# A change to a kernel

A Trainium2 kernel in raw Bass. Each change is traced through the code before it is run; then its result is given, and at the end why.

## The inputs

From the reference program:

~~~python
kernel_name = 'mk_recurrent_d1_jaxref_r4_818ee7'
_drawn_inputs = setup_inputs
def setup_inputs(seed: int=0):
    np.random.seed(seed)
    _w = jnp.asarray
    def _L0_attn_setup():
        import jax, jax.numpy as jnp
        import numpy as np
        THETA_BASE = 10000.0
        def _rope_tables(head_dim, seq_len):
            inv_freq = 1.0 / THETA_BASE ** (jnp.arange(0, head_dim, 2, dtype=jnp.float32) / head_dim)
            pos = jnp.arange(seq_len, dtype=jnp.float32)
            angles = pos[:, None] * inv_freq[None, :]
            angles = jnp.concatenate([angles, angles], axis=1)
            return (jnp.cos(angles), jnp.sin(angles))
        def _apply_rope(x, cos, sin):
            hd = x.shape[-1]
            x1, x2 = (x[..., :hd // 2], x[..., hd // 2:])
            rotated = jnp.concatenate([-x2, x1], axis=-1)
            return x * cos + rotated * sin
        key = jax.random.key(seed)
        ks = jax.random.split(key, 5)
        b, s, d = (2, 512, 256)
        x = jax.random.normal(ks[0], (b, s, d), dtype=jnp.float32)
        scale = 1.0 / np.sqrt(d)
        W_q = jax.random.normal(ks[1], (d, d), dtype=jnp.float32) * scale
        W_k = jax.random.normal(ks[2], (d, d), dtype=jnp.float32) * scale
        W_v = jax.random.normal(ks[3], (d, d), dtype=jnp.float32) * scale
        W_o = jax.random.normal(ks[4], (d, d), dtype=jnp.float32) * scale
        return {'x': x, 'W_q': W_q, 'W_k': W_k, 'W_v': W_v, 'W_o': W_o}
    _L0_attn_in = _L0_attn_setup()
    def _L0_ffn_setup():
        import jax, jax.numpy as jnp
        import numpy as np
        DIM = 256
        MLP_MULT = 4
        NUM_EXPERTS = 8
        EXPERT_HIDDEN = MLP_MULT * DIM // NUM_EXPERTS
        key = jax.random.key(seed)
        k_x, k_r, k_fc, k_pj = jax.random.split(key, 4)
        x = jax.random.normal(k_x, (4, 1024, DIM), dtype=jnp.float32)
        w_router = jax.random.normal(k_r, (NUM_EXPERTS, DIM), dtype=jnp.float32) * (1.0 / np.sqrt(DIM))
        w_fc = jax.random.normal(k_fc, (NUM_EXPERTS, EXPERT_HIDDEN, DIM), dtype=jnp.float32) * (1.0 / np.sqrt(DIM))
        w_proj = jax.random.normal(k_pj, (NUM_EXPERTS, DIM, EXPERT_HIDDEN), dtype=jnp.float32) * (1.0 / np.sqrt(EXPERT_HIDDEN))
        return {'x': x, 'w_router': w_router, 'w_fc': w_fc, 'w_proj': w_proj}
    _L0_ffn_in = _L0_ffn_setup()
    _d = {'L0_attn_x': _L0_attn_in['x'], 'L0_attn_W_q': _L0_attn_in['W_q'], 'L0_attn_W_k': _L0_attn_in['W_k'], 'L0_attn_W_v': _L0_attn_in['W_v'], 'L0_attn_W_o': _L0_attn_in['W_o'], 'L0_ffn_w_router': _L0_ffn_in['w_router'], 'L0_ffn_w_fc': _L0_ffn_in['w_fc'], 'L0_ffn_w_proj': _L0_ffn_in['w_proj']}
    _x0 = _d['L0_attn_x']
    _d['L0_attn_x'] = jax.random.normal(jax.random.fold_in(jax.random.key(seed), 1), (16, 1024, 256), dtype=_x0.dtype)
    del _x0
    return _d
def setup_inputs(seed=0):
    import zlib
    import numpy as np
    out = dict(_drawn_inputs(seed))
    spreads = {}
    factors = {}
    for name, (base, spread) in spreads.items():
        noise = np.random.default_rng([zlib.crc32(name.encode()), seed]).standard_normal(out[name].shape)
        drawn = base * np.exp(spread * noise) if base else spread * noise
        out[name] = jnp.asarray(drawn.astype(out[name].dtype))
    for name, factor in factors.items():
        out[name] = (out[name] * factor).astype(out[name].dtype)
    return out
~~~

## The kernel

This version passes the check below. Parts that the changes do not touch are left out, as marked.

~~~python
from contextlib import ExitStack
import numpy as np
import concourse.bass as bass
from concourse import mybir
F32 = mybir.dt.float32
BF16 = mybir.dt.bfloat16
F32R = mybir.dt.float32r
U32 = mybir.dt.uint32
ALU = mybir.AluOpType
ACT = mybir.ActivationFunctionType
P = 128
B, S, D = 16, 1024, 256
H, HD = 16, 16
E, HID = 8, 128
EPS = 1e-5
GH = 4
NG = H // GH
GW = GH * HD
TOK = 512
SUB = TOK // P
NT = B * S // TOK
TPB = S // TOK
DC = D // P
PARTS = 3
SLOT_Q = (0, 0, 0, 1, 1, 2)
SLOT_K = (0, 1, 2, 0, 1, 0)
KS = len(SLOT_Q) * HD
VW = 2 * HD
LOWEST = -3.0e38
NB = S // P
def project_phase(nc, ctx, x, w_all, w_fc, w_proj, rope, expert_ids, parts_dram, v_dram, ffn_dram):
    def sb(name, shape, dt=F32):
        return ctx.enter_context(nc.sbuf_tensor(name, shape, dt))
    def bank(name):
        return ctx.enter_context(nc.psum_tensor(name, [P, 512], F32))
    def sem(name):
        return ctx.enter_context(nc.semaphore(name))
    NQKV = w_all.shape[1]
# ... lines 39 to 71 left out
    W_RAW = (w_all_raw[:], w_fc_raw, w_proj_raw)
    W_HL = (w_all_hl, w_fc_hl, w_proj_hl)
# ... lines 74 to 119 left out
    F_ITEMS = DC + E
    M_ITEMS = 1 + E
    LN_OPS = 2 * SUB + 1
    RSTD_AT = 3
    ROUTE_OPS = 4
    W_ALL_CUT, W_FC_CUT, W_PROJ_CUT = 1, 2, 3
    CONSTS_LN = 2
    CONSTS = 6
    HI_DVE = [e for e in range(E - 3) if e % 2 == 0]
    HI_ACT = [e for e in range(E) if e not in HI_DVE]
    QKV_ORDER = [(what, s) for s in range(SUB) for what in ("vr", "qk")]
    def wait_high(eng, t, e):
        done, by = (hT_hi_dve, HI_DVE) if e in HI_DVE else (hT_hi_act, HI_ACT)
        eng.wait_ge(done, len(by) * t + by.index(e) + 1)
    def tiles(eng, body):
        for u in range(TPB):
            body(u, 0, u, u == 0, False)
        with eng.Fori(1, B - 1) as b:
            for u in range(TPB):
                body(b * TPB + u, b, u, False, False)
        for u in range(TPB):
            body((B - 1) * TPB + u, B - 1, u, False, True)
    block = ctx.enter_context(nc.Block())
    @block.sync
    def _(sp):
        def load_x(t, u):
            sp.dma_start(x_sb[:, u], x[t].rearrange("(s p) d -> p s d", p=P)).then_inc(x_loaded[u], 16)
# ... lines 147 to 169 left out
        sp.wait_ge(ffn_stored, 16 * NT)
    @block.gpsimd
    def _(pool):
        def rstd_of(t):
            pool.wait_ge(ln_chain, LN_OPS * (t + 1))
            if not (isinstance(t, int) and t == 0):
                pool.wait_ge(xn_ready, SUB * t)
            nc.gpsimd.tensor_tensor(rstd[:], var_eps[:], minus_half[:], ALU.pow).then_inc(rstd_ready, 1)
        def diagonal(m):
            nc.gpsimd.affine_select(out=m[:], in_=m[:], compare_op=ALU.not_equal, fill=1.0, base=0,
                                    pattern=[[-1, P]], channel_multiplier=1).then_inc(consts_ready, 1)
        nc.gpsimd.memset(ident[:], 0.0).then_inc(consts_zeroed, 1)
        nc.gpsimd.memset(minus_half[:], -0.5).then_inc(consts_ready, 1)
        pool.wait_ge(consts_zeroed, 1)
        diagonal(ident)
        pool.wait_ge(consts_ready, CONSTS_LN)
        rstd_of(0)
        nc.gpsimd.memset(ident_h[:], 0.0).then_inc(consts_zeroed, 1)
        nc.gpsimd.memset(pick[:], 1.0).then_inc(consts_zeroed, 1)
        nc.gpsimd.memset(v_sb[:], 0.0).then_inc(consts_zeroed, 1)
        nc.gpsimd.memset(onehotT[:], 0.0).then_inc(consts_ready, 1)
        pool.wait_ge(consts_zeroed, 4)
        diagonal(ident_h)
        ones = v_sb[:].rearrange("p g s (h c) -> p (g s h) c", h=GH)[:, :, HD:HD + 1]
        nc.gpsimd.memset(ones, 1.0).then_inc(consts_ready, 1)
        nc.gpsimd.affine_select(out=pick[:], in_=pick[:], compare_op=ALU.is_equal, fill=0.0, base=0,
                                pattern=[[-1, E], [0, HID]], channel_multiplier=1).then_inc(consts_ready, 1)
        def tile(t, b, u, first, last_seq):
            for s in range(SUB):
                pool.wait_ge(qk_used, SUB * t + s + 1)
                if first and s == 0:
                    pool.wait_ge(w_lo_cut, W_FC_CUT)
                if s == 0 and not first:
                    pool.wait_ge(qkT_ready, SUB * t)
                nc.gpsimd.tensor_tensor(roped[:, s, :], rope_c[:, s % 2, :], rope_s[:, s % 2, :],
                                        ALU.add).then_inc(roped_ready, 1)
            for e in range(E):
                wait_high(pool, t, e)
                if e == 0 and not first:
                    pool.wait_ge(o_ready, 2 * t)
                nc.gpsimd.tensor_tensor(hT_hl[1][:, e, :], square[:, e % 4, :], hT_hl[0][:, e, :].bitcast(F32),
                                        ALU.subtract).then_inc(hT_lo_ready, 1)
                if e == RSTD_AT and not (last_seq and u == 1):
                    rstd_of(t + 1)
            for s in range(SUB):
                pool.wait_ge(part2_done, SUB * t + s + 1)
                nc.gpsimd.tensor_tensor(parts[:, :, 2, s * P:(s + 1) * P],
                                        rest[:, s % 2].rearrange("p (b t) -> p b t", b=4),
                                        parts[:, :, 1, s * P:(s + 1) * P],
                                        ALU.subtract).then_inc(part3_done, 1)
        tiles(pool, tile)
    @block.scalar
    def _(act):
        def xT_hi(t):
            for c in range(DC):
                act.wait_ge(f_ready, F_ITEMS * t + c + 1)
                nc.scalar.activation(xT_hl[0][:, c, :], ps_f[c][:], ACT.Copy).then_inc(xT_hi_ready, 1)
        def w_hi(n):
            act.wait_ge(w_loaded[n], 16)
            nc.scalar.activation(W_HL[n][0][:], W_RAW[n], ACT.Copy).then_inc(w_hi_cut, 1)
# ... lines 230 to 249 left out
            def square_of(e):
                act.wait_ge(leaky_ready, E * t + e + 1)
                if first and e == 0:
                    act.wait_ge(w_lo_cut, W_PROJ_CUT)
                if not (first and e < 4):
                    act.wait_ge(hT_lo_ready, E * t + e - 3)
                nc.scalar.activation(square[:, e % 4, :], leaky[:, e % 4, :], ACT.Square).then_inc(squared, 1)
                if e in HI_ACT:
                    if e == HI_ACT[0] and not first:
                        act.wait_ge(o_ready, 2 * t)
                    nc.scalar.activation(hT_hl[0][:, e, :], leaky[:, e % 4, :],
                                         ACT.Square).then_inc(hT_hi_act, 1)
# ... lines 262 to 270 left out
            def two_parts(s):
                act.wait_ge(qkT_ready, SUB * t + s + 1)
                if s == 0 and not first:
                    act.wait_ge(parts_stored, 64 * t)
                nc.scalar.activation(parts[:, :, 0, s * P:(s + 1) * P],
                                     ps_m[:].rearrange("p (b t) -> p b t", b=4), ACT.Copy).then_inc(part1_done, 1)
                act.wait_ge(rest_ready, SUB * t + s + 1)
                nc.scalar.activation(parts[:, :, 1, s * P:(s + 1) * P],
                                     rest[:, s % 2].rearrange("p (b t) -> p b t", b=4),
                                     ACT.Copy).then_inc(part2_done, 1)
            def copy_ffn(i):
                act.wait_ge(o_ready, 2 * t + i + 1)
                if i == 0 and not first:
                    act.wait_ge(ffn_stored, 16 * t)
                nc.scalar.activation(ffn[:, i::2, :], ps_o[i][:].rearrange("p (a d) -> p a d", a=2),
                                     ACT.Copy).then_inc(o_used, 1)
# ... lines 287 to 296 left out
    def _(dve):
        def ln_stats(t, b, u):
            dve.wait_ge(x_loaded[u], 16 * (b + 1))
            for s in range(SUB):
                nc.vector.bn_stats(stats[:, s, :], x_sb[:, u, s, :]).then_inc(ln_chain, 1)
        def ln_aggregate(t, s):
            dve.wait_ge(ln_chain, LN_OPS * t + s + 1)
            dve.nop(nofuse=True)
            nc.vector.bn_aggr(mv[:, s, :], stats[:, s, :]).then_inc(ln_chain, 1)
        def ln_variance(t):
            dve.wait_ge(ln_chain, LN_OPS * t + 2 * SUB)
            nc.vector.tensor_scalar_add(var_eps[:], mv[:, :, 1], EPS).then_inc(ln_chain, 1)
        def ln_apply(t, u):
            dve.wait_ge(rstd_ready, t + 1)
            if not (isinstance(t, int) and t == 0):
                dve.wait_ge(f_ready, F_ITEMS * (t - 1) + DC)
            for s in range(SUB):
                nc.vector.tensor_scalar(xn[:, s, :], x_sb[:, u, s, :], mv[:, s, 0:1], rstd[:, s:s + 1],
                                        ALU.subtract, ALU.mult).then_inc(xn_ready, 1)
        def xT_lo(t):
            for c in range(DC):
                dve.wait_ge(xT_hi_ready, DC * t + c + 1)
                nc.vector.tensor_tensor(xT_hl[1][:, c, :], ps_f[c][:], xT_hl[0][:, c, :].bitcast(F32),
                                        ALU.subtract).then_inc(f_used, 1)
# ... lines 321 to 325 left out
        def w_lo(n):
            dve.wait_ge(w_loaded[n], 16)
            dve.wait_ge(w_hi_cut, n + 1)
            nc.vector.tensor_tensor(W_HL[n][1][:], W_RAW[n], W_HL[n][0][:].bitcast(F32),
                                    ALU.subtract).then_inc(w_lo_cut, 1)
# ... lines 331 to 335 left out
        def groups(ap):
            return ap.rearrange("p (a g c) -> p a g c", a=2, g=NG)
        def table(which, j, lo, hi):
            return rope_sb[:, j, which, :, lo:hi].unsqueeze(2).broadcast_to((P, 2, NG, hi - lo))
        HALF = GW // 2
# ... lines 341 to 354 left out
            def rope_parts(s):
                j = u * SUB + s
                dve.wait_ge(qk_ready, SUB * t + s + 1)
                if not (first and s < 2):
                    dve.wait_ge(roped_ready, SUB * t + s - 1)
                qk = groups(ps_qk[s % 2][:])
                rs = groups(rope_s[:, s % 2, :])
                nc.vector.tensor_tensor(groups(rope_c[:, s % 2, :]), qk, table(0, j, 0, GW), ALU.mult)
                nc.vector.tensor_tensor(rs[:, :, :, 0:HALF], qk[:, :, :, HALF:GW],
                                        table(1, j, 0, HALF), ALU.mult)
                nc.vector.tensor_tensor(rs[:, :, :, HALF:GW], qk[:, :, :, 0:HALF],
                                        table(1, j, HALF, GW), ALU.mult).then_inc(qk_used, 1)
# ... lines 367 to 407 left out
    def _(pe):
        def transpose_xn(t):
            pe.wait_ge(xn_ready, SUB * (t + 1))
            for c in range(DC):
                if not (isinstance(t, int) and t == 0):
                    pe.wait_ge(f_used, F_ITEMS * t - E + 4 + c + 1)
                for s in range(SUB):
                    mm = nc.tensor.transpose(ps_f[c][:, s * P:(s + 1) * P], xn[:, s, c * P:(c + 1) * P], ident[:])
                mm.then_inc(f_ready, 1)
        PASSES = [(c, i, j) for c in range(DC) for i, j in ((0, 0), (0, 1), (1, 0))]
        def three_passes(out, lhs, rhs, part=slice(None)):
            for c, i, j in PASSES[part]:
                mm = nc.tensor.matmul(out, lhs(i, c), rhs(j, c), start=((c, i, j) == PASSES[0]),
                                      stop=((c, i, j) == PASSES[-1]))
            return mm
# ... lines 423 to 428 left out
                def x_part(i, c):
                    return xT_hl[i][:, c, s * P:(s + 1) * P]
# ... lines 431 to 440 left out
            def hidden(e, part):
                if e in (2, 3) and part.start == 0:
                    pe.wait_ge(qk_used, SUB * t + SUB - 2 + e - 1)
                if e >= 4 and part.start == 0:
                    pe.wait_ge(f_used, F_ITEMS * t + DC + e - 3)
                mm = three_passes(ps_h[e % 4][:], lambda i, c: w_fc_hl[i][:, c, e * HID:(e + 1) * HID],
                                  lambda j, c: xT_hl[j][:, c, :], part)
                if part.stop == len(PASSES):
                    mm.then_inc(f_ready, 1)
            def spread_mask(e):
                pe.wait_ge(m_used, M_ITEMS * t + 1 + e)
                nc.tensor.matmul(ps_m[:], pick[:, e, :], onehotT[:], start=True, stop=True).then_inc(m_ready, 1)
# ... lines 453 to 475 left out
            def transpose_qk(s):
                pe.wait_ge(roped_ready, SUB * t + s + 1)
                if s == 0:
                    pe.wait_ge(m_used, M_ITEMS * (t + 1))
                else:
                    pe.wait_ge(rest_ready, SUB * t + s)
                for blk in range(4):
                    mm = nc.tensor.transpose(ps_m[:, blk * P:(blk + 1) * P], roped[:, s, blk * P:(blk + 1) * P],
                                             ident[:])
                mm.then_inc(qkT_ready, 1)
            def project_high(s, e):
                if s == 0:
                    wait_high(pe, t, e)
                for j in range(2):
                    nc.tensor.matmul(ps_o[s % 2][:, (s // 2) * D:(s // 2 + 1) * D],
                                     hT_hl[0][:, e, s * P:(s + 1) * P], w_proj_hl[j][:, e, :],
                                     start=(e == 0 and j == 0), stop=False)
            def project_low(s):
                for e in range(E):
                    if s == 0:
                        pe.wait_ge(hT_lo_ready, E * t + e + 1)
                    mm = nc.tensor.matmul(ps_o[s % 2][:, (s // 2) * D:(s // 2 + 1) * D],
                                          hT_hl[1][:, e, s * P:(s + 1) * P], w_proj_hl[0][:, e, :],
                                          start=False, stop=(e == E - 1))
                if s >= 2:
                    mm.then_inc(o_ready, 1)
# ... lines 502 to 519 left out
                for e in range(E):
                    project_high(s, e)
                transpose_qk(s)
                project_low(s)
        tiles(pe, tile)
def attention_phase(nc, ctx, parts_dram, v_dram, ctx_dram):
    def sb(name, shape, dt=F32):
        return ctx.enter_context(nc.sbuf_tensor(name, shape, dt))
    def bank(name, width=512):
        return ctx.enter_context(nc.psum_tensor(name, [P, width], F32))
    def sem(name):
        return ctx.enter_context(nc.semaphore(name))
    N = B * NG
    RING = NG
    KM = KS + PARTS
    HALVES = S // 512
    IB = 512 // P
    q_st = [sb(f"q_st{r}", [KM, HALVES, GH * 512], BF16) for r in range(RING)]
    k_st = [sb(f"k_st{r}", [KM, HALVES, GH * 512], BF16) for r in range(RING)]
    v_st = [sb(f"v_st{r}", [P, NB, GH * VW]) for r in range(RING)]
    mask = sb("mask", [P, S])
    dump = sb("dump", [P, 2, S], BF16)
    ident_f = sb("ident_f", [P, P])
    ident_b = sb("ident_b", [P, P], BF16)
    row_max = sb("row_max", [P, HALVES, GH * IB])
    max_parts = sb("max_parts", [P, HALVES, PARTS, GH * IB], BF16)
    max_rest = sb("max_rest", [P, HALVES, GH * IB])
    max_T = sb("max_T", [PARTS * GH * IB, HALVES, P], BF16)
    PB = 3
    probs = sb("probs", [P, PB, GH, 512])
    ctx_raw = sb("ctx_raw", [P, HALVES, 512])
    inv_sum = sb("inv_sum", [P, HALVES, IB * GH])
    ctx_out = sb("ctx_out", [P, HALVES, IB, GW])
    RB = 4
    ps_rows = bank("ps_rows", RB * 512)
    CB = 3
    ps_cols = [bank(f"ps_cols{i}") for i in range(CB)]
    ps_ctx = bank("ps_ctx")
    a_consts = sem("a_consts")
    a_zeroed = sem("a_zeroed")
    ones_set = sem("ones_set")
    operands_loaded = [sem(f"operands_loaded{r}") for r in range(RING)]
    slot_ready = sem("slot_ready")
    slot_done = sem("slot_done")
    max_chain = sem("max_chain")
    max_loaded = [sem(f"max_loaded{c}") for c in range(HALVES)]
    cols_ready = sem("cols_ready")
    exp_done = sem("exp_done")
    masked = sem("masked")
    pv_done = sem("pv_done")
    ctx_copied = sem("ctx_copied")
    inv_ready = sem("inv_ready")
    ctx_stored = [sem(f"ctx_stored{c}") for c in range(HALVES)]
    STEPS = []
    for c in range(HALVES):
        for j in range(IB * (c + 1)):
            q0 = max(P * j, 512 * c)
            STEPS.append((c, j, q0, 512 * (c + 1) - q0, len([s for s in STEPS if s[5]]), q0 == P * j))
    NS = len(STEPS)
    HALF_END = [IB, NS]
    N_DIAG = NB
    ITEMS = [(i, h) for c in range(HALVES) for i in range(IB * (c + 1) - 1, IB * c - 1, -1) for h in range(GH)]
    NI = len(ITEMS)
    MAX_OPS = 4
    MAX1_STEP, CTX1_STEP, CTX0_STEP, MAX0_STEP = 1, 3, 7, 7
    FIXED = 50
    total_cols = GH * sum(s[3] + FIXED for s in STEPS)
    total_rows = sum((i + 1) * P + FIXED for i, _ in ITEMS)
    AFTER = []
    done_cols = done_rows = at = 0
    for st in STEPS:
        for h in range(GH):
            done_cols += st[3] + FIXED
            out = []
            while at < NI and done_rows + ((ITEMS[at][0] + 1) * P + FIXED) // 2 <= total_rows * done_cols / total_cols:
                out.append(at)
                done_rows += (ITEMS[at][0] + 1) * P + FIXED
                at += 1
            AFTER.append(out)
    assert at == NI
    HALF_ITEMS = NI // 2
    SMALL = {("max", 1): MAX1_STEP, ("ctx", 1): CTX1_STEP, ("ctx", 0): CTX0_STEP, ("max", 0): MAX0_STEP}
    def slots(first, last):
        out = []
        for k in range(NS):
            for h in range(GH):
                if not last:
                    out += [(k, h, ("row", t)) for t in AFTER[GH * k + h]]
            for what, step in SMALL.items():
                if step == k and not (what == ("ctx", 1) and first) and not (what == ("max", 0) and last):
                    out.append((k, GH - 1, what))
        return out
    PRE = NI + 1
    PER = NI + len(SMALL)
    def base(n):
        return PRE if isinstance(n, int) and n == 0 else PRE - 1 + PER * n
    def kind(n):
        return isinstance(n, int) and n == 0, isinstance(n, int) and n == N - 1
    def number(n, what):
        return base(n) + [w for _, _, w in slots(*kind(n))].index(what) + 1
    def place():
        before = [("row", t) for t in range(NI)] + [("max", 0)]
        out, used, at = [], {}, 0
        for whats in [before] + [[w for _, _, w in slots(*f)] for f in
                                 ((True, False), (False, False), (False, False), (False, True))]:
            pos, placed = 0, []
            for what in whats:
                wide = what[0] == "row" and ITEMS[what[1]][0] >= IB
                pos += pos % 2 if wide else 0
                banks = [(pos + i) % RB for i in range(2 if wide else 1)]
                last_use = max(used.get(x, -1) for x in banks)
                placed.append((banks[0], at - last_use if last_use >= 0 else None))
                used.update({x: at for x in banks})
                pos += len(banks)
                at += 1
            out.append(placed)
        assert out[2] == out[3]
        return out[0], out[1], out[2], out[4]
    BEFORE, *IN_GROUP = place()
    def placed(n):
        first, last = kind(n)
        return IN_GROUP[0 if first else 2 if last else 1]
    FIRST_EVEN = {True: PRE % 2, False: (PRE - 1) % 2}
    def small_bank(i):
        return ps_rows[:, 512 * i:512 * (i + 1)].bitcast(BF16)
    assert PER % 2 == 0 and (GH * NS) % CB == 0 and NS % PB == 0
    def groups(eng, body):
        for r in range(RING):
            body(r, r, r == 0, False)
        with eng.Fori(1, B - 1) as b:
            for r in range(RING):
                body(b * RING + r, r, False, False)
        for r in range(RING):
            body((B - 1) * RING + r, r, False, r == RING - 1)
    def ctx_slot(n, c):
        if c == 0:
            return number(n, ("ctx", 0))
        if isinstance(n, int) and n == N - 1:
            return base(n) + len(slots(*kind(n))) + 1
        return number(n + 1, ("ctx", 1))
    block = ctx.enter_context(nc.Block())
    LOAD = 16 * (2 * len(SLOT_Q) + 1)
    @block.sync
    def _(sp):
        def load(b, r):
            done = operands_loaded[r]
            for a, (dst, slots) in enumerate(((q_st[r], SLOT_Q), (k_st[r], SLOT_K))):
                for slot, part in enumerate(slots):
                    src = parts_dram[:, 2 * a + r // 2, part, (r % 2) * GW:(r % 2 + 1) * GW, :].rearrange(
                        "(b c) (d h) t -> b d c (h t)", c=TPB, h=GH)[b]
                    sp.dma_start(dst[slot * HD:(slot + 1) * HD], src).then_inc(done, 16)
            src = v_dram[:, r].rearrange("(b c) p n -> b p c n", c=TPB)[b]
            sp.dma_start(v_st[r][:].rearrange("p (c s) n -> p c (s n)", c=TPB), src).then_inc(done, 16)
        def load_max(n, r, c):
            if c == 1:
                sp.wait_ge(slot_done, number(n, ("max", 1)))
            elif isinstance(n, int) and n == 0:
                sp.wait_ge(slot_done, PRE)
            else:
                sp.wait_ge(slot_done, number(n - 1, ("max", 0)))
            sp.dma_start(q_st[r][KS:KM, c, :], max_T[:, c, :]).then_inc(max_loaded[c], 16)
        def store_ctx(n, b, r, c):
            sp.wait_ge(slot_done, ctx_slot(n, c))
            sp.dma_start(ctx_dram[b * TPB + c, :, :, r * GW:(r + 1) * GW], ctx_out[:, c]).then_inc(ctx_stored[c], 16)
        for r in range(RING - 1):
            load(0, r)
        load_max(0, 0, 0)
        def group(n, b, r, first, last):
            load_max(n, r, 1)
            r3, b3 = (r + 3) % RING, b + (r + 3) // RING
            if not (isinstance(b3, int) and b3 >= B):
                if not first:
                    sp.wait_ge(pv_done, NS * n)
                load(b3, r3)
            if not first:
                store_ctx(n - 1, b - (1 if r == 0 else 0), (r - 1) % RING, 1)
            store_ctx(n, b, r, 0)
            if not last:
                load_max(n + 1, (r + 1) % RING, 0)
        for r in range(RING):
            group(r, 0, r, r == 0, False)
        with sp.Fori(1, B - 1) as b:
            for r in range(RING):
                group(b * RING + r, b, r, False, False)
        for r in range(RING):
            group((B - 1) * RING + r, B - 1, r, False, r == RING - 1)
        store_ctx(N - 1, B - 1, RING - 1, 1)
        for c in range(HALVES):
            sp.wait_ge(ctx_stored[c], 16 * N)
    @block.gpsimd
    def _(pool):
        nc.gpsimd.memset(mask[:], 0.0).then_inc(a_zeroed, 1)
        nc.gpsimd.memset(ident_f[:], 0.0).then_inc(a_zeroed, 1)
        nc.gpsimd.memset(ident_b[:], 0.0).then_inc(a_zeroed, 1)
        pool.wait_ge(a_zeroed, 3)
        nc.gpsimd.affine_select(out=mask[:, S - P:S], in_=mask[:, S - P:S], compare_op=ALU.is_ge, fill=LOWEST,
                                base=0, pattern=[[-1, P]], channel_multiplier=1).then_inc(a_consts, 1)
        for m in (ident_f, ident_b):
            nc.gpsimd.affine_select(out=m[:], in_=m[:], compare_op=ALU.not_equal, fill=1.0, base=0,
                                    pattern=[[-1, P]], channel_multiplier=1).then_inc(a_consts, 1)
        def group(n, r, first, last):
            for k, (c, j, q0, w, diag_before, diag) in enumerate(STEPS):
                if diag:
                    pool.wait_ge(exp_done, GH * (NS * n + k + 1))
                    pool.nop(nofuse=True)
                    tri = probs[:, k % PB, :, 0:P]
                    nc.gpsimd.affine_select(out=tri, in_=tri, compare_op=ALU.is_ge, fill=0.0, base=0,
                                            pattern=[[0, GH], [1, P]], channel_multiplier=-1).then_inc(masked, 1)
        groups(pool, group)
    @block.scalar
    def _(act):
        def copy_ctx(n, c):
            act.wait_ge(pv_done, NS * n + HALF_END[c])
            if not (isinstance(n, int) and n == 0):
                act.wait_ge(slot_done, ctx_slot(n - 1, c))
            nc.scalar.activation(ctx_raw[:, c, :], ps_ctx[:], ACT.Copy).then_inc(ctx_copied, 1)
        def group(n, r, first, last):
            for k, (c, j, q0, w, diag_before, diag) in enumerate(STEPS):
                if not (first and k < PB):
                    act.wait_ge(pv_done, NS * n + k - PB + 1)
                for h in range(GH):
                    act.wait_ge(cols_ready, GH * (NS * n + k) + h + 1)
                    nc.scalar.activation(probs[:, k % PB, h, 0:w], ps_cols[(GH * k + h) % CB][:, 0:w],
                                         ACT.Exp).then_inc(exp_done, 1)
                if k == 0 and not first:
                    copy_ctx(n - 1, 1)
                if k == HALF_END[0]:
                    copy_ctx(n, 0)
        groups(act, group)
        copy_ctx(N - 1, 1)
    @block.vector
    def _(dve):
        def row_item(t, slot, even, bank, fresh):
            i, h = ITEMS[t]
            n = (i + 1) * P
            if not fresh:
                dve.wait_ge(slot_done, slot - 1)
            dve.wait_ge(slot_ready, slot + 1)
            dve.nop(nofuse=True)
            at = h * IB + i % IB
            nc.vector.tensor_tensor_reduce(out=dump[:, even, 0:n], in0=ps_rows[:, 512 * bank:512 * bank + n],
                                           in1=mask[:, S - n:S],
                                           scale=1.0, scalar=LOWEST, op0=ALU.add, op1=ALU.max,
                                           accum_out=row_max[:, i // IB, at:at + 1]).then_inc(slot_done, 1)
        def split_max(m, c, i, rows_done, parts_used):
            chain = MAX_OPS * (2 * m + c)
            mp = max_parts[:, c]
            if i == 0:
                dve.wait_ge(slot_done, rows_done)
                if parts_used is not None:
                    dve.wait_ge(slot_done, parts_used)
                nc.vector.tensor_scalar(mp[:, 0], row_max[:, c], -1.0, None, ALU.mult).then_inc(max_chain, 1)
            elif i == 1:
                dve.wait_ge(max_chain, chain + 1)
                nc.vector.scalar_tensor_tensor(max_rest[:, c], row_max[:, c], -1.0, mp[:, 0],
                                               ALU.mult, ALU.subtract).then_inc(max_chain, 1)
            elif i == 2:
                dve.wait_ge(max_chain, chain + 2)
                nc.vector.tensor_copy(mp[:, 1], max_rest[:, c]).then_inc(max_chain, 1)
            else:
                dve.wait_ge(max_chain, chain + 3)
                nc.vector.tensor_tensor(mp[:, 2], max_rest[:, c], mp[:, 1], ALU.subtract).then_inc(max_chain, 1)
        def copy_max(m, c, slot, bank):
            if not (isinstance(m, int) and m == 0):
                dve.wait_ge(max_loaded[c], 16 * m)
            dve.wait_ge(slot_ready, slot + 1)
            nc.vector.tensor_copy(max_T[:, c, :], small_bank(bank)[0:PARTS * GH * IB, 0:P])\
                .then_inc(slot_done, 1)
        def normalise(m, c, slot, bank):
            dve.wait_ge(slot_ready, slot + 1)
            if not (isinstance(m, int) and m == 0):
                dve.wait_ge(ctx_stored[c], 16 * m)
            raw = ps_rows[:, 512 * bank:512 * (bank + 1)].rearrange("p (i h e) -> p (i h) e", i=IB, h=GH)
            nc.vector.reciprocal(inv_sum[:, c, :], raw[:, :, HD]).then_inc(inv_ready, 1)
            dve.wait_ge(inv_ready, 2 * m + c + 1)
            nc.vector.tensor_tensor(ctx_out[:, c].rearrange("p i (h e) -> p (i h) e", h=GH), raw[:, :, 0:HD],
                                    inv_sum[:, c, :].unsqueeze(2).broadcast_to((P, IB * GH, HD)),
                                    ALU.mult).then_inc(slot_done, 1)
        for r in range(RING):
            nc.vector.memset(k_st[r][KS:KM], 1.0).then_inc(ones_set, 1)
        dve.wait_ge(a_consts, 3)
        for t in range(NI):
            row_item(t, t, t % 2, BEFORE[t][0], t < 2)
            if HALF_ITEMS <= t < HALF_ITEMS + MAX_OPS:
                split_max(0, 0, t - HALF_ITEMS, HALF_ITEMS, None)
        copy_max(0, 0, NI, BEFORE[NI][0])
        def group(n, r, first, last):
            whats = [w for _, _, w in slots(first, last)]
            parts_used = None if first else number(n - 1, ("max", 1))
            if last:
                for i in range(MAX_OPS):
                    split_max(n, 1, i, base(n), parts_used)
            half = None if last else whats.index(("row", HALF_ITEMS - 1))
            assert last or whats.index(("max", 1)) >= MAX_OPS and whats.index(("max", 0)) > half + MAX_OPS
            for at, (what, arg) in enumerate(whats):
                slot, bank = base(n) + at, placed(n)[at][0]
                if what == "row":
                    row_item(arg, slot, (at + FIRST_EVEN[first]) % 2, bank, False)
                elif what == "max":
                    copy_max(n + 1 - arg, arg, slot, bank)
                else:
                    normalise(n - arg, arg, slot, bank)
                if not last and at < MAX_OPS:
                    split_max(n, 1, at, base(n), parts_used)
                if not last and half < at <= half + MAX_OPS:
                    split_max(n + 1, 0, at - half - 1, base(n) + half + 1,
                              PRE if first else number(n - 1, ("max", 0)))
        groups(dve, group)
        last_slot = base(N - 1) + len(slots(False, True))
        normalise(N - 1, 1, last_slot, 0)
    @block.tensor
    def _(pe):
        def banks_free(slot, distance):
            if distance is not None:
                pe.wait_ge(slot_done, slot - distance + 1)
        def row_item(r, t, slot, bank, distance):
            i, h = ITEMS[t]
            banks_free(slot, distance)
            q = q_st[r][0:KS, i // IB, h * 512 + (i % IB) * P:h * 512 + (i % IB + 1) * P]
            n = (i + 1) * P
            for c in range((n + 511) // 512):
                w = min(512, n - 512 * c)
                mm = nc.tensor.matmul(ps_rows[:, 512 * (bank + c):512 * (bank + c) + w], q,
                                      k_st[r][0:KS, c, h * 512:h * 512 + w], start=True, stop=True)
            mm.then_inc(slot_ready, 1)
        def transpose_max(n, c, slot, bank, distance):
            banks_free(slot, distance)
            pe.wait_ge(max_chain, MAX_OPS * (2 * n + c + 1))
            pe.nop(nofuse=True)
            nc.tensor.transpose(small_bank(bank)[0:PARTS * GH * IB, 0:P],
                                max_parts[:, c].rearrange("p a n -> p (a n)"), ident_b[:]).then_inc(slot_ready, 1)
        def transpose_ctx(n, c, slot, bank, distance):
            banks_free(slot, distance)
            pe.wait_ge(ctx_copied, 2 * n + c + 1)
            for i in range(IB):
                mm = nc.tensor.transpose(ps_rows[:, 512 * bank + i * P:512 * bank + (i + 1) * P],
                                         ctx_raw[:, c, i * P:(i + 1) * P], ident_f[:])
            mm.then_inc(slot_ready, 1)
        def values(n, r, k):
            c, j, q0, w, diag_before, diag = STEPS[k]
            if diag:
                pe.wait_ge(masked, N_DIAG * n + diag_before + 1)
            else:
                pe.wait_ge(exp_done, GH * (NS * n + k + 1))
            if j == 0 and c == 1:
                pe.wait_ge(ctx_copied, 2 * n + 1)
            if j == 0 and c == 0 and not (isinstance(n, int) and n == 0):
                pe.wait_ge(ctx_copied, 2 * n)
            o = q0 - 512 * c
            for h in range(GH):
                mm = nc.tensor.matmul(ps_ctx[VW * h:VW * (h + 1), o:o + w], v_st[r][:, j, VW * h:VW * (h + 1)],
                                      probs[:, k % PB, h, 0:w], start=(j == 0), stop=(j == IB * (c + 1) - 1),
                                      tile_position=(0, VW * h))
            mm.then_inc(pv_done, 1)
        pe.wait_ge(a_consts, 3)
        pe.wait_ge(ones_set, RING)
        pe.wait_ge(operands_loaded[0], LOAD)
        for t in range(NI):
            row_item(0, t, t, *BEFORE[t])
        transpose_max(0, 0, NI, *BEFORE[NI])
        def group(n, r, first, last):
            r1 = (r + 1) % RING
            if not last:
                if isinstance(n, int):
                    pe.wait_ge(operands_loaded[r1], LOAD * ((n + 1) // RING + 1))
                else:
                    pe.wait_ge(operands_loaded[r1], LOAD * loads_before(r1))
            todo = [(k, h, what, base(n) + at, placed(n)[at]) for at, (k, h, what) in enumerate(slots(first, last))]
            for k, (c, j, q0, w, diag_before, diag) in enumerate(STEPS):
                if j == 0:
                    pe.wait_ge(max_loaded[c], 16 * (n + 1))
                for h in range(GH):
                    if not (first and GH * k + h < CB):
                        pe.wait_ge(exp_done, GH * (NS * n + k) + h - CB + 1)
                    nc.tensor.matmul(
                        ps_cols[(GH * k + h) % CB][:, 0:w],
                        k_st[r][:, j // IB, h * 512 + (j % IB) * P:h * 512 + (j % IB + 1) * P],
                        q_st[r][:, c, h * 512 + q0 - 512 * c:(h + 1) * 512],
                        start=True, stop=True).then_inc(cols_ready, 1)
                    for _, _, (what, arg), slot, where in [x for x in todo if x[:2] == (k, h)]:
                        if what == "row":
                            row_item(r1, arg, slot, *where)
                        elif what == "max":
                            transpose_max(n + 1 - arg, arg, slot, *where)
                        else:
                            transpose_ctx(n - arg, arg, slot, *where)
                if k > 0:
                    values(n, r, k - 1)
                elif not first:
                    values(n - 1, (r - 1) % RING, NS - 1)
        loop = []
        def loads_before(r1):
            return loop[0] + (2 if r1 == 0 else 1)
        for r in range(RING):
            group(r, r, r == 0, False)
        with pe.Fori(1, B - 1) as b:
            loop.append(b)
            for r in range(RING):
                group(b * RING + r, r, False, False)
        for r in range(RING):
            group((B - 1) * RING + r, r, False, r == RING - 1)
        values(N - 1, RING - 1, NS - 1)
        last_slot = base(N - 1) + len(slots(False, True))
        pe.wait_ge(slot_done, last_slot)
        transpose_ctx(N - 1, 1, last_slot, 0, None)
def output_phase(nc, ctx, x, w_o, ctx_dram, ffn_dram, out):
    def sb(name, shape, dt=F32):
        return ctx.enter_context(nc.sbuf_tensor(name, shape, dt))
    def bank(name):
        return ctx.enter_context(nc.psum_tensor(name, [P, 512], F32))
    def sem(name):
        return ctx.enter_context(nc.semaphore(name))
    RING = 4
    W = SUB * D
    w_o_sb = sb("w_o_sb", [P, DC, D])
    ident_o = sb("ident_o", [P, P])
    c_sb = sb("c_sb", [P, RING, SUB, D])
    f_sb = sb("f_sb", [P, RING, W])
    r_sb = sb("r_sb", [P, RING, W])
    gate = sb("gate", [P, 2, W])
    cT = sb("cT", [P, 2, DC, TOK])
    prod = sb("prod", [P, 2, W])
    ps_cT = [[bank(f"ps_cT{u}{c}") for c in range(DC)] for u in range(2)]
    ps_y = [[bank(f"ps_y{u}{i}") for i in range(2)] for u in range(2)]
    o_zeroed = sem("o_zeroed")
    o_consts = sem("o_consts")
    wo_loaded = sem("wo_loaded")
    in_loaded = [sem(f"in_loaded{r}") for r in range(RING)]
    cT_ready = sem("cT_ready")
    cT_copied = sem("cT_copied")
    gate_ready = sem("gate_ready")
    y_ready = sem("y_ready")
    y_used = sem("y_used")
    out_ready = sem("out_ready")
    out_stored = [sem(f"out_stored{r}") for r in range(RING)]
    def tiles(eng, body):
        for r in range(RING):
            body(r, 0, r, True)
        with eng.Fori(1, NT // RING) as k:
            for r in range(RING):
                body(k * RING + r, k, r, False)
    block = ctx.enter_context(nc.Block())
    @block.sync
    def _(sp):
        sp.dma_start(w_o_sb[:], w_o.rearrange("(c p) n -> p c n", p=P)).then_inc(wo_loaded, 16)
        def tile(t, k, r, first):
            if not first:
                sp.wait_ge(out_stored[r], 16 * k)
                sp.nop(nofuse=True)
            sp.dma_start(c_sb[:, r], ctx_dram[t]).then_inc(in_loaded[r], 16)
            sp.dma_start(f_sb[:, r], ffn_dram[t]).then_inc(in_loaded[r], 16)
            sp.dma_start(r_sb[:, r].rearrange("p (s d) -> p s d", s=SUB),
                         x[t].rearrange("(s p) d -> p s d", p=P)).then_inc(in_loaded[r], 16)
        tiles(sp, tile)
    @block.gpsimd
    def _(pool):
        nc.gpsimd.memset(ident_o[:], 0.0).then_inc(o_zeroed, 1)
        pool.wait_ge(o_zeroed, 1)
        nc.gpsimd.affine_select(out=ident_o[:], in_=ident_o[:], compare_op=ALU.not_equal, fill=1.0, base=0,
                                pattern=[[-1, P]], channel_multiplier=1).then_inc(o_consts, 1)
        def tile(t, k, r, first):
            pool.wait_ge(out_ready, 2 * (t + 1))
            pool.dma_start(out[t].rearrange("(s p) d -> p s d", p=P),
                           r_sb[:, r].rearrange("p (s d) -> p s d", s=SUB)).then_inc(out_stored[r], 16)
        tiles(pool, tile)
        for r in range(RING):
            pool.wait_ge(out_stored[r], 16 * (NT // RING))
    @block.scalar
    def _(act):
        def tile(t, k, r, first):
            u = r % 2
            act.wait_ge(in_loaded[r], 48 * (k + 1))
            if not (first and r < 2):
                act.wait_ge(y_used, 2 * (t - 1))
            nc.scalar.activation(gate[:, u], f_sb[:, r], ACT.Silu).then_inc(gate_ready, 1)
            for c in range(DC):
                act.wait_ge(cT_ready, DC * t + c + 1)
                if not (first and r < 2):
                    act.wait_ge(y_ready, 2 * (t - 1))
                nc.scalar.activation(cT[:, u, c, :], ps_cT[u][c][:], ACT.Copy).then_inc(cT_copied, 1)
        tiles(act, tile)
    @block.vector
    def _(dve):
        def tile(t, k, r, first):
            u = r % 2
            dve.wait_ge(in_loaded[r], 48 * (k + 1))
            dve.wait_ge(gate_ready, t + 1)
            for i in range(2):
                cols = slice(512 * i, 512 * (i + 1))
                dve.wait_ge(y_ready, 2 * t + i + 1)
                nc.vector.tensor_tensor(prod[:, u, cols], ps_y[u][i][:], gate[:, u, cols], ALU.mult).then_inc(y_used, 1)
            for i in range(2):
                cols = slice(512 * i, 512 * (i + 1))
                dve.wait_ge(y_used, 2 * t + i + 1)
                nc.vector.tensor_tensor(r_sb[:, r, cols], prod[:, u, cols], r_sb[:, r, cols],
                                        ALU.add).then_inc(out_ready, 1)
        tiles(dve, tile)
    @block.tensor
    def _(pe):
        pe.wait_ge(o_consts, 1)
        pe.wait_ge(wo_loaded, 16)
        def tile(t, k, r, first):
            u = r % 2
            pe.wait_ge(in_loaded[r], 48 * (k + 1))
            for c in range(DC):
                if not (first and r < 2):
                    pe.wait_ge(cT_copied, DC * (t - 2) + c + 1)
                for s in range(SUB):
                    mm = nc.tensor.transpose(ps_cT[u][c][:, s * P:(s + 1) * P], c_sb[:, r, s, c * P:(c + 1) * P],
                                             ident_o[:])
                mm.then_inc(cT_ready, 1)
            pe.wait_ge(cT_copied, DC * (t + 1))
            for i in range(2):
                if not (first and r < 2):
                    pe.wait_ge(y_used, 2 * (t - 2) + i + 1)
                for s in (2 * i, 2 * i + 1):
                    for c in range(DC):
                        mm = nc.tensor.matmul(ps_y[u][i][:, (s % 2) * D:(s % 2 + 1) * D],
                                              cT[:, u, c, s * P:(s + 1) * P], w_o_sb[:, c, :],
                                              start=(c == 0), stop=(c == DC - 1))
                mm.then_inc(y_ready, 1)
        tiles(pe, tile)
def gated_attention(nc, x, w_all, w_o, w_fc, w_proj, rope, expert_ids, out):
    parts_dram = nc.dram_tensor("parts_dram", (NT, 4, PARTS, P, TOK), BF16, kind="Internal").ap()
    v_dram = nc.dram_tensor("v_dram", (NT, NG, P, SUB * GH * VW), F32, kind="Internal").ap()
    ffn_dram = nc.dram_tensor("ffn_dram", (NT, P, SUB * D), F32, kind="Internal").ap()
    ctx_dram = nc.dram_tensor("ctx_dram", (NT, P, SUB, D), F32, kind="Internal").ap()
    x_t = x.rearrange("b (u t) d -> (b u) t d", t=TOK)
    out_t = out.rearrange("b (u t) d -> (b u) t d", t=TOK)
    with ExitStack() as ctx:
        project_phase(nc, ctx, x_t, w_all, w_fc, w_proj, rope, expert_ids, parts_dram, v_dram, ffn_dram)
    with ExitStack() as ctx:
        attention_phase(nc, ctx, parts_dram, v_dram, ctx_dram)
    with ExitStack() as ctx:
        output_phase(nc, ctx, x_t, w_o, ctx_dram, ffn_dram, out_t)
def rope_table():
    inv = (1.0 / np.float32(10000.0) ** (np.arange(0, HD, 2, dtype=np.float32) / np.float32(HD))).astype(np.float32)
    angle = np.arange(S, dtype=np.float32)[:, None] * inv[None, :]
    cos, sin = np.cos(angle), np.sin(angle)
    cos = np.concatenate([cos, cos], axis=1)
    sin = np.concatenate([-sin, sin], axis=1)
    both = np.stack([cos, sin], axis=1)[:, :, None, :, None]
    scale = np.array([HD ** -0.5, 1.0], np.float32).reshape(1, 1, 2, 1, 1)
    both = np.broadcast_to(both * scale, (S, 2, 2, HD, GH))
    return np.ascontiguousarray(both.reshape(S, 2, 2, GW), dtype=np.float32)
def kernel(**inputs):
    import concourse.bacc as _bacc
    from concourse.bass_utils import run_bass_kernel_spmd as _run
    a = {k: np.asarray(v) for k, v in inputs.items()}
    def group_columns(w):
        return w.reshape(D, NG, GH, HD).transpose(0, 1, 3, 2).reshape(D, D)
    arrays = {
        "x": a["L0_attn_x"],
        "w_all": np.concatenate([group_columns(a["L0_attn_W_q"]), group_columns(a["L0_attn_W_k"]),
                                 a["L0_attn_W_v"], a["L0_ffn_w_router"].T], axis=1),
        "w_o": a["L0_attn_W_o"],
        "w_fc": a["L0_ffn_w_fc"].transpose(2, 0, 1).reshape(D, E * HID),
        "w_proj": a["L0_ffn_w_proj"].transpose(2, 0, 1),
        "rope": rope_table(),
        "expert_ids": np.broadcast_to(np.arange(E, dtype=np.float32), (P, E)),
    }
    arrays = {f"in_{k}_dram": np.ascontiguousarray(v) for k, v in arrays.items()}
    nc = _bacc.Bacc("TRN2", target_bir_lowering=False, num_devices=1)
    args = [nc.dram_tensor(k, v.shape, mybir.dt.from_np(v.dtype), kind="ExternalInput").ap()
            for k, v in arrays.items()]
    args.append(nc.dram_tensor("out_0_dram", (B, S, D), F32, kind="ExternalOutput").ap())
# ... lines 1086 to 1089 left out
~~~

## The check

Each version is built for the chip and then run in the instruction-level simulator with its race detector on. The run must end, and the outputs must be finite and agree with the reference within bounds. A version can fail by a data race, a semaphore race, a deadlock, NaN or inf, wrong values, a read of memory that it has not written, or a refusal by the build. The simulator fills memory that was never written with NaN and refuses most reads of bytes that still belong to an earlier tile. The race detector takes semaphore waits and drains, with what follows from them, as order. Queue order serves between TensorE's matmuls and transposes, except in the row-tile case below; on another engine it does not order a compute instruction's write after an earlier compute instruction's read, whatever the distance. It also counts as data races, when nothing orders them, two engines on one PSUM bank and 32-partition quadrant, reads included; two matmuls from different row tiles of one tiling mode into one bank and quadrant; and two Pool instructions in which different Q7 cores both read or both write the same 16 partitions, the cores being counted from each operand's start partition. A wait on an engine's compute instruction covers its earlier compute instructions. Most reads of SBUF or PSUM bytes last written under another tensor's name are refused, padding included.

## Change 1, to the kernel above

~~~diff
--- before.py
+++ after.py
@@ -717,6 +717,9 @@
         for m in (ident_f, ident_b):
             nc.gpsimd.affine_select(out=m[:], in_=m[:], compare_op=ALU.not_equal, fill=1.0, base=0,
                                     pattern=[[-1, P]], channel_multiplier=1).then_inc(a_consts, 1)
+        pool.wait_ge(a_consts, 3)
+        for r in range(RING):
+            nc.gpsimd.memset(k_st[r][KS:KM], 1.0).then_inc(ones_set, 1)
         def group(n, r, first, last):
             for k, (c, j, q0, w, diag_before, diag) in enumerate(STEPS):
                 if diag:
@@ -795,8 +798,6 @@
             nc.vector.tensor_tensor(ctx_out[:, c].rearrange("p i (h e) -> p (i h) e", h=GH), raw[:, :, 0:HD],
                                     inv_sum[:, c, :].unsqueeze(2).broadcast_to((P, IB * GH, HD)),
                                     ALU.mult).then_inc(slot_done, 1)
-        for r in range(RING):
-            nc.vector.memset(k_st[r][KS:KM], 1.0).then_inc(ones_set, 1)
         dve.wait_ge(a_consts, 3)
         for t in range(NI):
             row_item(t, t, t % 2, BEFORE[t][0], t < 2)
@@ -872,11 +873,11 @@
                                       tile_position=(0, VW * h))
             mm.then_inc(pv_done, 1)
         pe.wait_ge(a_consts, 3)
-        pe.wait_ge(ones_set, RING)
         pe.wait_ge(operands_loaded[0], LOAD)
         for t in range(NI):
             row_item(0, t, t, *BEFORE[t])
         transpose_max(0, 0, NI, *BEFORE[NI])
+        pe.wait_ge(ones_set, RING)
         def group(n, r, first, last):
             r1 = (r + 1) % RING
             if not last:
~~~

### Trace

1. Hunks in order.
 - Hunk 1 (Pool): after the three `affine_select` setups, adds `pool.wait_ge(a_consts, 3)` and four `nc.gpsimd.memset(k_st[r][KS:KM], 1.0)` instructions, each incrementing `ones_set` by 1.
 - Hunk 2 (Vector): removes the same four memsets and their `ones_set` increments.
 - Hunk 3 (TensorE): moves `pe.wait_ge(ones_set, RING)` from before the row prologue to after `transpose_max(0, 0, NI, ...)` and before any `group` call.

2. Operand of the new memsets. KS = 6·16 = 96 and KM = 99, so each writes partitions 96 to 98 of a `[99, 2, 2048]` bf16 tensor, 4096 elements per partition. The target is SBUF, so the rule in the Trainium skill's GPSIMD reference against PSUM operands is not touched, and that page lists `memset` among the engine's operations. The value 1.0 is exact in bf16. No space changes.

3. Do all readers of those rows still come after the writes? The row prologue reads `k_st[r][0:KS, c, ...]` with r = 0, which is partitions 0 to 95 only. The stationary side is `q_st[r][0:KS, ...]`. `transpose_max` reads `max_parts` and `ident_b`. None of these needs the ones. The first reader of rows 96 to 98 is the column matmul, `k_st[r][:, j // IB, ...]`, inside `group(0, ...)`. The nested function is only defined above; its instructions are emitted at the calls, after the moved wait. With RING = 4, the semaphore reaches 4 only after the fourth memset, so r = 0, 1, 2 and 3 are all covered. Middle trips, such as n = 4·b in the Fori, and the last, n = 63, issue later on the same queue. The rows are never rewritten: `load` writes `dst[slot * HD:(slot + 1) * HD]`, ending at partition 96 for slot 5. Rows 96 to 98 are therefore written under `k_st{r}` before they are read.

4. Do the row-prologue reads of `k_st[0]` still have their other wait? `pe.wait_ge(operands_loaded[0], LOAD)` stays, with LOAD = 16·13 = 208. The later `group(0)` waits for `operands_loaded[1]`. The DMA into partitions 0 to 95 and the memset into 96 to 98 are disjoint bytes, so their concurrency is harmless.

5. Pool cores, new memsets against the earlier setup. A memset starting at partition 96 counts its cores from 96, so core 0 writes 96 to 98. The `ident_b` select spans 0 to 127, where core 6 has 96 to 111. The skill's GPSIMD reference warns that consecutive Pool instructions are no barrier between cores, so could core 0 and core 6 both be writing that group of partitions? The added `pool.wait_ge(a_consts, 3)` needs the mask select plus both identity selects, three increments in all, and closes it. Those selects themselves follow `pool.wait_ge(a_zeroed, 3)`, which covers the earlier full-width memsets.

6. Memsets against each other: all four start at 96 and use core 0 on the same partitions, in different tensors. Different cores never meet there.

7. Memsets against the later Pool work. The next Pool instruction is the `probs` select at n = 0, k = 0, spanning 0 to 127, with core 6 again on 96 to 111. It waits on `exp_done` ≥ 4. Those four come from ScalarE, which waits `cols_ready` 1 to 4, produced by column matmuls behind `pe.wait_ge(ones_set, RING)`. The chain memset, `ones_set`, matmul, Exp, select orders them. Had the moved wait landed after those matmuls, this link would be gone; it stands before them.

8. Semaphores. `ones_set` has one incrementing engine now as before, 4 increments and one wait for 4. `a_consts` gains a third waiter, still at its full total of 3, so no alternative increment can satisfy it.

9. Deadlock. Pool's added wait depends only on its own earlier selects. PE in the prologue depends on `slot_done` and `max_chain` from Vector, which in turn needs `a_consts` and `slot_ready`; none needs `ones_set` or anything behind the moved wait. `load_max(0, 0, 0)` waits `slot_done` ≥ PRE = 33, supplied by `copy_max` after `transpose_max`. Thus no cycle forms.

10. The Vector removal. The removed block held no waits, and no Vector instruction read `k_st`. `dve.wait_ge(a_consts, 3)` still precedes the first row item, which reads `mask`. Vector and Pool port sharing only delays either side.

11. Weighing. The riskiest access is core 0's write at partitions 96 to 98 beside core 6's full-width selects. Ahead of it `pool.wait_ge(a_consts, 3)` closes the gap; behind it `pe.wait_ge(ones_set, RING)` through `exp_done` does. Values are identical. No fault was found, and the version is expected to pass.

Verdict before the run: it passes the check (chance of passing: 94 in 100).

### Result

The version passed the check.

## Why change 1 passed

A near version failed with a data race:

~~~text
RaceCondition: Serialization hazard (Pool instruction with Q7 core 6 writing SBUF partitions 96-111 then Pool instruction with Q7 core 0 writing SBUF partitions 96-111): the earlier instruction is Pool instruction #565 and engine Pool is only synchronized with Pool instructions through #562 when the current instruction issues; two Q7 cores both reading, or both writing, the same 16 SBUF partitions at the same time can corrupt data and hang the Pool engine (seen on trn2 hardware). Make the Pool engine wait for the earlier instruction's completion before it issues the current one.
Earlier instruction:
[cut]
~~~

From that version to this one:

~~~diff
--- before.py
+++ after.py
@@ -718,4 +718,5 @@
             nc.gpsimd.affine_select(out=m[:], in_=m[:], compare_op=ALU.not_equal, fill=1.0, base=0,
                                     pattern=[[-1, P]], channel_multiplier=1).then_inc(a_consts, 1)
+        pool.wait_ge(a_consts, 3)
         for r in range(RING):
             nc.gpsimd.memset(k_st[r][KS:KM], 1.0).then_inc(ones_set, 1)
~~~

The risky place is the Pool stream where the `k_st[r][KS:KM]` memsets follow the three setup `affine_select` instructions. KS is 96 and KM is 99, so each memset starts at partition 96. The message counts its core 0 as working on partitions 96-111. A select that starts at partition 0 gives the same partitions to core 6. Both write, and the message states the rule: two Q7 cores both writing the same 16 partitions must be ordered by a wait for the earlier instruction's completion.

The near version lacks only `pool.wait_ge(a_consts, 3)`. Its message says Pool is synchronized only through #562 when the later instruction issues, while the earlier writer is #565. The existing `pool.wait_ge(a_zeroed, 3)` covers the setup memsets but none of the selects. Likely, #565 is the `ident_b` select, the third one after #562, and the later instruction is the first `k_st` memset; the message does not name them.

In this version the added wait needs all three `a_consts` increments, and the only incrementers are those three selects. The memsets therefore issue after the selects have completed. The four memsets all put the same core 0 on those partitions, so they do not clash with one another.

On a chip. No chip run of this version is shown, and a pass in the simulator leaves that open.

The trace in hindsight. The forecast was right. Step 5 decided it: it placed core 0 of the memset and core 6 of the full-width select on partitions 96 to 111 and closed the pair with the added wait, which is the pair of cores the near version's message names. Recounted: KS = 6·16 = 96, KM = 99, LOAD = 16·13 = 208, NI = 32, PRE = 33, and the first `probs` select waits for `exp_done` 4. The pass settles, for the simulator, the doubt about later Pool work in step 7 and the deadlock question in step 9. No step rested on left-out lines.

To carry over. When a memset on a partition slice starting above 0 is moved to Pool, count its Q7 cores from its own start partition and check that a completion wait separates it from neighbouring Pool instructions whose different cores write the same 16 partitions.
